# A change to a kernel

A Trainium2 kernel in Tile. Each change is traced through the code before it is run; then its result is given, and at the end why.

## The inputs

The reference program's inputs, by name, type and shape:

~~~text
x: float32 [8, 384, 32, 32]
L0_conv_norm_w: float32 [384]
L0_conv_in_proj_w: float32 [768, 384]
L0_conv_conv1d_w: float32 [384, 4]
L0_conv_conv1d_b: float32 [384]
L0_conv_x_proj_w: float32 [56, 384]
L0_conv_dt_proj_w: float32 [384, 24]
L0_conv_dt_proj_b: float32 [384]
L0_conv_A_log: float32 [384, 16]
L0_conv_D_param: float32 [384]
L0_conv_out_proj_w: float32 [384, 384]
L0_conv_scale_mod: float32 [1]
L0_conv_dw_w: float32 [384, 3, 3]
L0_conv_dw_b: float32 [384]
L0_conv_res_scale: float32 [1]
L1_attn_Wq: float32 [384, 64]
L1_attn_Wk: float32 [384, 64]
L1_attn_Wv: float32 [384, 384]
L1_ffn_c_fc_1: float32 [1536, 32]
L1_ffn_c_fc_2: float32 [1, 12]
L1_ffn_c_proj_1: float32 [32, 1536]
L1_ffn_c_proj_2: float32 [12, 1]
~~~

## The kernel

This version passes the check below. Parts that the changes do not touch are left out, as marked.

~~~python
import math
from contextlib import ExitStack
import concourse.bass as bass
import concourse.tile as tile
from concourse import mybir
from concourse._compat import with_exitstack
from concourse.masks import make_causal_mask, make_identity
F32 = mybir.dt.float32
AF = mybir.ActivationFunctionType
ALU = mybir.AluOpType
AX = mybir.AxisListType
P = 128
HB = 512
STEPS = [(1, 1), (1, 0), (0, 0), (0, 1)]
POOL_C = (1, 4, 7)
TMP, SIDE = 5, 5
REPS = 1
RUSH = 3.0
START, LATER = -40.0, -8.0
class _Op:
    __slots__ = (
        "eng", "call", "args", "kw", "due", "rush", "seq", "cost", "tail", "bytes", "table", "batch", "tiles", "rank",
        "succ", "left", "ready", "preds", "issued",
    )
class _Engine:
    def __init__(self, plan, name, real):
        self._plan, self._name, self._real = plan, name, real
    def __getattr__(self, method):
        def record(*args, **kw):
            self._plan.add(self._name, getattr(self._real, method), method, args, kw)
        return record
class Plan:
    SETS = {
# ... lines 34 to 36 left out
    SWITCH = 1.3
    LOOSE = ("w", "tmp", "side")
    HURRY = 16.0
    PATIENCE = 3.0
    HOP = 0.15
    RATE = 260e3
    LAND = 2.2
    AHEAD = 9.0
    FAR = 1 << 24
# ... lines 46 to 58 left out
    def tile(self, pool, shape, tag, bufs=1):
        if tag not in self.slots:
            self.slots[tag] = [
                pool.tile(shape, F32, tag=f"{tag}{i}", name=f"{tag}_{i}") for i in range(bufs)
            ]
        like = self.slots[tag][0]
        pattern, size = [], 1
        for n in reversed(shape[1:]):
            pattern.insert(0, (size, n))
            size *= n
        pattern.insert(0, (like.ap[0][0], shape[0]))
        self.tags.append(tag)
        return bass.AP(like.tensor, like.offset + (len(self.tags) - 1) * self.FAR, pattern)
    def _bind(self, t):
        if not isinstance(t, bass.AP) or t.offset < self.FAR:
            return t
        tile, off = divmod(t.offset, self.FAR)
        return bass.AP(self.slots[self.tags[tile]][self.slot[tile]].tensor, off, t.ap)
    def add(self, eng, call, method, args, kw):
        op = _Op()
        op.eng, op.call, op.args, op.kw = eng, call, args, kw
        op.due, op.rush, op.seq = self.due, self.rush, len(self.ops)
        outs = [args[0]] + [v for k, v in kw.items() if k == "accum_out"]
# ... lines 82 to 85 left out
        op.tail, op.bytes = self.HOP, 0
        op.table, op.batch = None, self.batch
        if method == "dma_start":
            op.bytes = math.prod(outs[0].shape) * 4
            op.cost = 0.45 if eng == "sync" else 1.0
        elif eng == "tensor":
            once = kw.get("is_transpose") or method == "transpose"
            narrow = outs[0].shape[0] <= 32
            low = ins[0].shape[0] <= 32
            op.cost = (1.3 if once or low else 0.95 if narrow else 2.0) * max(n, 64) / 1e3
            op.tail += 0.2
        elif eng == "vector":
            scan = method == "tensor_tensor_scan"
            op.cost = 0.14 + (2.09 if scan else 1.04) * n / 1e3
            if method == "scalar_tensor_tensor":
                op.cost += 0.06
            if method in ("tensor_copy", "bn_aggr"):
                op.cost = 0.16
        elif eng == "scalar":
            aps = sum(1 for k, v in kw.items() if k in ("scale", "bias") and isinstance(v, bass.AP))
# ... lines 106 to 110 left out
        self.ops.append(op)
    def spread(self, gen, a, e):
        marks = [len(self.ops)]
        for _ in gen:
            marks.append(len(self.ops))
        if marks[-1] < len(self.ops):
            marks.append(len(self.ops))
        k = len(marks) - 1
        for i in range(k):
            for op in self.ops[marks[i] : marks[i + 1]]:
                op.due = a + (e - a) * i / k
    def _span(self, t):
        dims = list(t.ap)
        tile, off = divmod(t.offset, self.FAR)
        if t.space != bass.MemoryType.DRAM:
            off %= self.slots[self.tags[tile]][0].ap[0][0] if tile else dims[0][0]
            dims = dims[1:]
        lo = off + sum(min(0, s * (c - 1)) for s, c in dims)
        hi = off + sum(max(0, s * (c - 1)) for s, c in dims) + 1
        return tile, lo, hi
# ... lines 131 to 170 left out
    def order(self):
# ... lines 172 to 181 left out
        table, kept = None, 0.0
# ... lines 183 to 194 left out
        def closed(name):
            for op in life[name]:
                if not all(o.issued or name in o.tiles for o in op.preds):
                    return False
                for t in op.tiles:
                    if t != name and t not in self.slot:
                        tag = tag_of[t]
                        if queue[tag][0] != t or not free[tag]:
                            return False
            return True
        def at(op):
            t = op.ready
            for name in op.tiles:
                if name in self.slot:
                    continue
                tag = tag_of[name]
                if not free[tag]:
                    return None
                if queue[tag][0] != name and not (tag in self.LOOSE and closed(name)):
                    return None
                t = max(t, min(free[tag])[0])
            if op.table not in (None, table) and batches.get(batch):
                t = max(t, kept + self.PATIENCE)
            return t
# ... lines 219 to 267 left out
    def issue(self):
        table = None
        with self.tc.manual_schedule():
            for op in self.order():
                if op.table is not None and op.table != table:
                    table = op.table
                    self.nc.scalar.preload_act_table_set(table)
                args = [self._bind(v) for v in op.args]
                op.call(*args, **{k: self._bind(v) for k, v in op.kw.items()})
# ... lines 277 to 297 left out
):
    nc = tc.nc
    NB, C, H, W = x.shape
    L = H * W
    NC = C // P
    NS = a_log.shape[1]
    R = dt_wT.shape[0]
    NX = xp_wT.shape[1]
    NJ = cp1T.shape[1]
    NI = C // NJ
    NF = cp1T.shape[0] // P
    NG = P // NJ
    CG = 16
    NE = P // CG
    SG = NS // NE
    NQ = 4
    NU = C // (NQ * CG)
    NT = HB // P
    HR = HB // W
    const = ctx.enter_context(tc.tile_pool(name="const", bufs=1))
    l0 = ctx.enter_context(tc.tile_pool(name="l0", bufs=1))
    l1 = ctx.enter_context(tc.tile_pool(name="l1", bufs=1))
    dram = ctx.enter_context(tc.tile_pool(name="dram", bufs=1, space=bass.MemoryType.DRAM))
    ps_y = ctx.enter_context(tc.tile_pool(name="ps_y", bufs=1, space=bass.MemoryType.PSUM))
    ps_b = ctx.enter_context(tc.tile_pool(name="ps_b", bufs=1, space=bass.MemoryType.PSUM))
    ps_w = ctx.enter_context(tc.tile_pool(name="ps_w", bufs=1, space=bass.MemoryType.PSUM))
    rota = ["w"]
    def bank():
        rota.append(rota.pop(0))
        if rota[-1] == "w":
            return plan.tile(ps_w, [P, HB], "w", 2)
        return plan.tile(ps_b, [P, HB], rota[-1])
    xv = x.rearrange("b (cc p) h w -> b p cc (h w)", p=P)
    ov = out.rearrange("b (cc p) h w -> b cc p (h w)", p=P)
    plan = Plan(nc, tc)
    ident = const.tile([P, P], F32, name="ident")
    make_identity(nc, ident)
    ones = const.tile([P, P], F32, name="ones")
    nc.vector.memset(ones, 1.0)
    eps = const.tile([P, 2], F32, name="eps")
    nc.vector.memset(eps[:, 0:1], 1e-6)
    nc.vector.memset(eps[:, 1:2], 1e-5)
    cmask = const.tile([P, P], F32, name="cmask")
    make_causal_mask(nc, cmask, -1e30)
    def weight(shape, nm):
        return plan.tile(const, shape, nm)
    def load(src, shape, nm, eng=plan.sync):
        t = weight(shape, nm)
        eng.dma_start(t, src)
        return t
    plan.due = START
    vec = load(vecs, [P, 5, NC], "vec")
    v_norm, v_cb, v_dtb, v_d, v_dwb = (vec[:, i] for i in range(5))
    plan.due = START + 0.2
    win = load(in_wT[:, :C].rearrange("(cc p) e -> p cc e", p=P), [P, NC, C], "win")
    xp = load(xp_wT.rearrange("(cc p) e -> p cc e", p=P), [P, NC, NX], "xp")
    dtw = load(dt_wT, [R, C], "dtw")
    xps = weight([P, NC, NX], "xps")
    plan.vector.tensor_copy(xps[:, :, :R], xp[:, :, :R])
    for w in range(2):
        cols = slice(R + w * NS, R + (w + 1) * NS)
        for cc in range(NC):
            plan.vector.tensor_copy(
                xps[:, cc, cols].rearrange("p (n g) -> p n g", g=SG),
                xp[:, cc, cols].rearrange("p (g n) -> p n g", g=SG),
            )
    KT = conv1d_w.shape[1]
    BC = P // KT
    cw = weight([P, 2, C // BC], "cw")
    taps = conv1d_w.rearrange("(i c) k -> c k i", c=BC)
    for k in range(KT):
        plan.gpsimd.dma_start(cw[k::KT, 0], taps[:, k])
        plan.gpsimd.dma_start(cw[k::KT, 1], taps[:, KT - 1 - k])
    same = weight([P, BC], "same")
    plan.vector.reduce_sum(same, ident.rearrange("p (c k) -> p c k", k=KT), axis=AX.X)
    cwt = weight([P, 2, C // BC, BC], "cwt")
    for d in (1, 0):
        for i in range(C // BC):
            plan.vector.tensor_scalar_mul(cwt[:, d, i], same, cw[:, d, i : i + 1])
    UP = KT - 1
    up = plan.tile(dram, [C, L + 2 * UP], "up")
    none = weight([P, NC, UP], "none")
    plan.vector.memset(none, 0.0)
    for at in (0, L + UP):
        plan.gpsimd.dma_start(
            up[:, at : at + UP].rearrange("(cc p) t -> p cc t", p=P), none
        )
    nega = weight([P, C // CG, SG], "nega")
    logs = a_log.rearrange("(j c q) n -> j q c n", c=CG, q=NQ)
    for j in range(C // CG // NQ):
        for q in range(NQ):
            for g in range(SG):
                plan.gpsimd.dma_start(
                    nega[:, j * NQ + q, g : g + 1], logs[j, q, :, g * NE : (g + 1) * NE]
                )
    negf = nega.rearrange("p j g -> p (j g)")
    plan.scalar.activation(negf, negf, AF.Exp)
    plan.vector.tensor_scalar_mul(negf, negf, -1.0)
    ddiag = weight([P, NC, P], "ddiag")
    turn = "p (r q) -> p q r"
    for cc in range(NC):
# ... lines 399 to 408 left out
    plan.due = LATER
    row_sb = load(row.to_broadcast([P, row.shape[1]]), [P, row.shape[1]], "row_sb")
    rs = row_sb[:, 1:2]
    c2 = row_sb[:, 2 : 2 + NI]
    cp2 = row_sb[:, 2 + NI : 2 + 2 * NI]
    gs = weight([P, 2], "gs")
    plan.vector.tensor_mul(gs[:, 0:1], row_sb[:, 0:1], rs)
    plan.vector.tensor_scalar_mul(gs[:, 1:2], rs, 0.5)
    gsc, hrs = gs[:, 0:1], gs[:, 1:2]
    dww = load(dw_w.rearrange("(cc p) kh kw -> p cc (kh kw)", p=P), [P, NC, 9], "dww")
    raw = plan.tile(l0, [P, NQ, HB], "hs", 5).rearrange("p q t -> p (q t)")[:, : NC * C]
    raw = raw.rearrange("p (cc e) -> p cc e", cc=NC)
    plan.sync.dma_start(raw, in_wT[:, C:].rearrange("(cc p) e -> p cc e", p=P))
    wz = weight([P, NC, C], "wz")
    for cc in range(NC):
        for m in range(NC):
            cols = slice(m * P, (m + 1) * P)
            plan.gpsimd.tensor_copy(
                wz[:, cc, cols].rearrange("p (q r) -> p q r", q=NQ),
                raw[:, cc, cols].rearrange(turn, q=NQ),
            )
    wout = weight([P, NC, C], "wout")
    for cc in range(NC):
# ... lines 432 to 443 left out
    K = wq.shape[1]
    for nm, w in (("wqs", wq), ("wks", wk)):
# ... lines 446 to 448 left out
        for cc in range(NC):
# ... lines 450 to 468 left out
    carry = weight([P, NU * SG, NQ], "carry")
    xn_t, z_t = {}, {}
    def tmp():
        return plan.tile(l0, [P, HB], "tmp", TMP)
    def load_x(b, h):
        xt = [tmp() for _ in range(NC)]
        for cc in range(NC):
            plan.sync.dma_start(xt[cc], xv[b, :, cc, h * HB : (h + 1) * HB])
        return xt
    def norm_in(b, h):
        xt = load_x(b, h)
        yield
        if b not in xn_t:
            xn_t[b] = plan.tile(l0, [P, NC, L], "xn")
        xn = xn_t[b]
        cols = slice(h * HB, (h + 1) * HB)
        ms = bank()
        for cc in range(NC):
            plan.scalar.square(xn[:, cc, cols], xt[cc])
            plan.tensor.matmul(ms, ones, xn[:, cc, cols], start=cc == 0, stop=cc == NC - 1)
        plan.scalar.activation(ms, ms, AF.Ln, bias=eps[:, 0:1], scale=1.0 / C)
        plan.scalar.activation(ms, ms, AF.Exp, scale=-0.5)
        for cc in range(NC):
            plan.vector.scalar_tensor_tensor(
                xn[:, cc, cols], xt[cc], v_norm[:, cc : cc + 1], ms, ALU.mult, ALU.mult
            )
        yield
        for m in range(NC):
            pu = bank()
            for cc in range(NC):
                plan.tensor.matmul(
                    pu, win[:, cc, m * P : (m + 1) * P], xn[:, cc, cols],
                    start=cc == 0, stop=cc == NC - 1,
                )
            u = tmp()
            plan.scalar.copy(u, pu)
            plan.sync.dma_start(up[m * P : (m + 1) * P, UP + h * HB : UP + (h + 1) * HB], u)
            yield
    sg_t = {}
    def conv(b, h):
        xn = xn_t[b]
        for cc in range(NC):
            img = xn[:, cc].rearrange("p (h w) -> p h w", w=W)
            cols = slice(h * HB, (h + 1) * HB)
            pc = bank()
            sv = pc.rearrange("p (h w) -> p h w", w=W)
            plan.scalar.activation(
                pc, xn[:, cc, cols], AF.Identity,
                bias=v_dwb[:, cc : cc + 1], scale=dww[:, cc, 4:5],
            )
            for k in (0, 1, 2, 3, 5, 6, 7, 8):
                dy, dx = k // 3 - 1, k % 3 - 1
                r0, r1 = max(h * HR, -dy), min((h + 1) * HR, H - dy)
                c0, c1 = max(0, -dx), min(W, W - dx)
                o = sv[:, r0 - h * HR : r1 - h * HR, c0:c1]
                plan.vector.scalar_tensor_tensor(
                    o, img[:, r0 + dy : r1 + dy, c0 + dx : c1 + dx],
                    dww[:, cc, k : k + 1], o, ALU.mult, ALU.add,
                )
            sg = sg_t[b, h, cc] = tmp()
            plan.scalar.copy(sg, pc)
            yield
    lx_t, zs_t = {}, {}
    def local(b, h):
        cols = slice(h * HB, (h + 1) * HB)
        lx = lx_t[b, h] = plan.tile(dram, [C, HB], "lx", 4)
        for cc in range(NC):
            xt = tmp()
            plan.sync.dma_start(xt, xv[b, :, cc, cols])
            sg = sg_t[b, h, cc]
            plan.scalar.activation(sg, sg, AF.Identity, bias=hrs, scale=hrs)
            plan.gpsimd.tensor_mul(sg, sg, xn_t[b][:, cc, cols])
            plan.gpsimd.tensor_add(xt, xt, sg)
            plan.sync.dma_start(lx[cc * P : (cc + 1) * P], xt)
            yield
    def gate(b, h):
        z = z_t[b, h] = plan.tile(l0, [P, NC, HB], "uc", 2)
        for m in range(NC):
            pz = bank()
            for cc in range(NC):
                plan.tensor.matmul(
                    pz, wz[:, cc, m * P : (m + 1) * P],
                    xn_t[b][:, cc, h * HB : (h + 1) * HB],
                    start=cc == 0, stop=cc == NC - 1,
                )
            plan.scalar.copy(z[:, m], pz)
            yield
    def keep_gate(b, h):
        zs = zs_t[b, h] = plan.tile(dram, [P, NC, HB], "zs", 4)
        plan.sync.dma_start(zs, z_t[b, h])
    uc_t, prep_t = {}, {}
    def conv_tokens(b, h, dirs):
        a, e = (0 if 0 in dirs else UP), HB + (UP if 1 in dirs else 0)
        for d in dirs:
            uc_t[b, STEPS.index((d, h))] = plan.tile(l0, [P, NC, HB], "uc", 2)
        for cc in range(NC):
            rep = plan.tile(l0, [P, P // BC, HB + UP], "rep", REPS)
            for i in range(P // BC):
                row = up[cc * P + i * BC : cc * P + (i + 1) * BC]
                src = bass.AP(
                    row.tensor, row.offset + h * HB + a, [row.ap[0], (1, KT), (1, e - a)]
                )
                plan.sync.dma_start(rep[:, i, a:e], src)
            yield
            for d in dirs:
                pc = bank()
                for i in range(P // BC):
                    plan.tensor.matmul(
                        pc[i * BC : (i + 1) * BC], cwt[:, d, cc * (P // BC) + i],
                        rep[:, i, d * UP : d * UP + HB],
                        start=True, stop=True, skip_group_check=True,
                    )
                plan.scalar.activation(
                    uc_t[b, STEPS.index((d, h))][:, cc], pc, AF.Identity,
                    bias=v_cb[:, cc : cc + 1],
                )
            yield
    def prepare(b, si):
        uc = uc_t[b, si]
        ud = plan.tile(dram, [C, HB], "ud", 8)
        for cc in range(NC):
            plan.sync.dma_start(ud[cc * P : (cc + 1) * P], uc[:, cc])
        px = bank()
        for cc in range(NC):
            plan.tensor.matmul(px[:NX], xps[:, cc], uc[:, cc], start=cc == 0, stop=cc == NC - 1)
        xd = plan.tile(l0, [NX, HB], "xd")
        plan.scalar.copy(xd, px[:NX])
        bd = plan.tile(dram, [2 * NS, HB], "bd", 8)
        plan.sync.dma_start(bd, xd[R:])
        yield
        kept = [plan.tile(dram, [NC * 2 * CG, NQ * HB], nm, 8) for nm in ("dd", "db")]
        for cc in range(NC):
            pd = bank()
            plan.tensor.matmul(pd, dtw[:, cc * P : (cc + 1) * P], xd[:R], start=True, stop=True)
            sp, dl = tmp(), tmp()
            bias = v_dtb[:, cc : cc + 1]
            plan.scalar.activation(sp, pd, AF.Abs, bias=bias)
            plan.scalar.activation(dl, pd, AF.Relu, bias=bias)
            plan.scalar.activation(sp, sp, AF.Exp, scale=-1.0)
            plan.scalar.activation(sp, sp, AF.Ln, bias=ones[:, 0:1])
            plan.gpsimd.tensor_add(dl, dl, sp)
            plan.gpsimd.tensor_mul(uc[:, cc], uc[:, cc], dl)
            for kd, t in zip(kept, (dl, uc[:, cc])):
                rows = kd[cc * 2 * CG : (cc + 1) * 2 * CG]
                plan.sync.dma_start(rows.rearrange("r (q t) -> (r q) t", q=NQ), t)
            yield
        prep_t[b, si] = (ud, bd, *kept)
    y_t = {}
    def side():
        return plan.tile(l0, [P, HB], "side", SIDE)
    def scan(b, si):
        d, h = STEPS[si]
        ud, bd, dd, db = prep_t[b, si]
        save, restore = si in (0, 2), si in (1, 3)
        n_u = NU * SG
        t0 = (4 * b + si) * n_u
        br = []
        for g in range(SG):
            plan.due = t0 + g - 4.0
            br.append(plan.tile(l0, [P, HB], "br", 3))
            plan.sync.dma_start(
                br[g], bd[g:NS:SG].unsqueeze(0).to_broadcast([CG, NE, HB])
            )
        plan.due = t0 - 1.5
        cr = plan.tile(l0, [P, SG, HB], "cr")
        rows = bd[NS:].rearrange("(n g) t -> n (g t)", g=SG)
# ... lines 635 to 639 left out
        for g in range(SG):
            plan.due = t0 + g - 0.3
            cb.append(plan.tile(ps_b, [P, HB], "cb", SG))
            plan.scalar.copy(cb[g], cr[:, g])
        for k in range(n_u):
# ... lines 645 to 647 left out
            if g == 0:
                rows = slice(q * CG, (q + 1) * CG)
                wide = [CG, NE, NQ * HB]
                plan.due = t - 3.6
                du = plan.tile(l0, [P, NQ, HB], "hs", 5)
                plan.sync.dma_start(
                    du.rearrange("p q t -> p (q t)"), db[rows].unsqueeze(1).to_broadcast(wide)
                )
                plan.due = t - 3.4
                dl = []
                for i in range(0, NQ, 2):
                    dl.append(plan.tile(l0, [P, 2, HB], "dl", 3))
                    plan.sync.dma_start(
                        dl[-1].rearrange("p q t -> p (q t)"),
                        dd[rows, i * HB : (i + 2) * HB].unsqueeze(1).to_broadcast([CG, NE, 2 * HB]),
                    )
                if part == 0:
                    plan.due = t - 2.0
                    ut = side()
                    plan.sync.dma_start(ut, ud[cc * P : (cc + 1) * P])
                    if si >= 2:
                        y0 = side()
                        plan.sync.dma_start(y0, y_t[b, h, cc])
                    plan.due, plan.rush = t + 0.5, RUSH
                    y = plan.tile(ps_y, [P, HB], "y")
                    plan.tensor.matmul(y, ddiag[:, cc], ut, start=True, stop=False,
                                       skip_group_check=True)
                    if si >= 2:
                        plan.tensor.matmul(y, ident, y0, start=False, stop=False,
                                           skip_group_check=True)
                    plan.rush = 0.0
            plan.due = t - 1.5
            hs = du if g == SG - 1 else plan.tile(l0, [P, NQ, HB], "hs", 5)
            plan.gpsimd.tensor_mul(hs, du, br[g].unsqueeze(1).to_broadcast([P, NQ, HB]))
            for i in range(NQ):
                j = (2 * cc + part) * NQ + i
                plan.due = t + (-0.8, -0.6, -0.4, 0.01)[i]
                da = plan.tile(ps_b, [P, HB], "da", 3)
                plan.scalar.activation(da, dl[i // 2][:, i % 2], AF.Exp, scale=nega[:, j, g : g + 1])
                plan.due = t + 0.18 * i
                o, a = hs[:, i], da
                if d:
                    o, a = o[:, ::-1], a[:, ::-1]
                init = carry[:, k, i : i + 1] if restore else 0.0
                plan.vector.tensor_tensor_scan(o, a, o, init, ALU.mult, ALU.add)
            if save:
                plan.due, plan.rush = t + 0.6, RUSH
# ... lines 695 to 709 left out
            if done:
                if si < 2:
# ... lines 712 to 715 left out
                    y_t[b, h, cc] = plan.tile(dram, [P, HB], "yd", 8)
# ... lines 717 to 731 left out
        for cc in range(NC):
# ... lines 733 to 750 left out
    def token_norm(t1, ti0):
        mv = plan.tile(l1, [P, NT, 2], "mv")
        for i in range(NT):
            st = plan.tile(l1, [P, nc.vector.BN_STATS_DIM], "st", 2)
            plan.vector.bn_stats(st, t1[:, ti0 + i])
            plan.vector.bn_aggr(mv[:, i], st)
        nrm = plan.tile(l1, [P, 2, NT], "nrm", 2)
        plan.scalar.activation(nrm[:, 0], mv[:, :, 1], AF.Ln, bias=eps[:, 1:2])
        plan.scalar.activation(nrm[:, 0], nrm[:, 0], AF.Exp, scale=-0.5)
        plan.gpsimd.tensor_scalar_mul(nrm[:, 1], mv[:, :, 0], -1.0)
        plan.gpsimd.tensor_mul(nrm[:, 1], nrm[:, 1], nrm[:, 0])
        return nrm
    def normed(t1, ti0, nrm, i):
        xt = plan.tile(l1, [P, C], "xt", 2)
        plan.scalar.activation(
            xt, t1[:, ti0 + i], AF.Identity,
            scale=nrm[:, 0, i : i + 1], bias=nrm[:, 1, i : i + 1],
        )
        return xt
    kv_t = {}
    def attention(b, hh, t1):
        if b not in kv_t:
            kv_t[b] = (
                plan.tile(l1, [P, L], "k"),
                plan.tile(l1, [P, L // P, C], "v"),
            )
        k_all, v_all = kv_t[b]
        half = slice(hh * HB, (hh + 1) * HB)
        nrm = token_norm(t1, hh * NT)
        yield
        xT = plan.tile(l1, [P, NF, HB // 2], "gl").rearrange("p f t -> p (f t)")
# ... lines 782 to 796 left out
        def turned(w, nm):
            dst = plan.tile(l1, [P, HB], "q")
            pq = bank()
            for cc in range(NC):
                plan.tensor.matmul(pq, w[:, cc], xT[:, cc], start=cc == 0, stop=cc == NC - 1)
            plan.vector.tensor_mul(dst, pq, cs)
            return dst
# ... lines 804 to 806 left out
        plan.tensor.matmul(pk, fold, kp, start=True, stop=True)
# ... lines 808 to 820 left out
        for i in range(NT):
# ... lines 822 to 824 left out
            sm = plan.tile(l1, [P, 8], "sm", 2)
            scores = []
            for g, (s0, s1) in enumerate(spans):
# ... lines 828 to 833 left out
                if diag:
                    plan.tensor.matmul(
                        pg[:, s1 - s0 - P : s1 - s0], ident, cmask, start=False, stop=True
                    )
                plan.vector.reduce_max(sm[:, g : g + 1], pg[:, : s1 - s0], axis=AX.X)
                scores.append(pg)
            if ng == 2:
                plan.vector.reduce_max(sm[:, 3:4], sm[:, 0:2], axis=AX.X)
            top = sm[:, 3:4] if ng == 2 else sm[:, 0:1]
            plan.vector.tensor_scalar_mul(sm[:, 2:3], top, -sscale)
            pr = plan.tile(l1, [P, L], "p", 2)
            for g, (s0, s1) in enumerate(spans):
                plan.scalar.activation(
                    pr[:, s0:s1], scores[g][:, : s1 - s0], AF.Exp,
                    bias=sm[:, 2:3], scale=sscale, accum_out=sm[:, 4 + g : 5 + g],
                )
            yield
            total = sm[:, 4:5]
            if ng == 2:
                total = sm[:, 7:8]
                plan.vector.reduce_sum(total, sm[:, 4:6], axis=AX.X)
            plan.vector.reciprocal(sm[:, 6:7], total)
            pT = plan.tile(l1, [P, L], "p", 2)
            for s0, s1 in spans:
                pg = bank()
                for s in range(s0, s1, P):
                    plan.tensor.transpose(pg[:, s - s0 : s - s0 + P], pr[:, s : s + P], ident)
                plan.scalar.copy(pT[:, s0:s1], pg[:, : s1 - s0])
            yield
            pa = bank()
            for j in range(ti + 1):
                plan.tensor.matmul(
                    pa[:, :C], pT[:, j * P : (j + 1) * P], v_all[:, j],
                    start=j == 0, stop=j == ti,
                )
            plan.vector.scalar_tensor_tensor(
                t1[:, ti], pa[:, :C], sm[:, 6:7], t1[:, ti], ALU.mult, ALU.add
            )
            yield
    def feed_forward(b, hh, t1, direct=False):
        nrm = token_norm(t1, hh * NT)
        yield
        xr = plan.tile(l1, [P, NT, NJ], "xr")
# ... lines 877 to 881 left out
        px = bank()
        for i in range(NT):
            for g in range(2):
                plan.tensor.matmul(
                    px[g * NJ : (g + 1) * NJ, i * P : (i + 1) * P], xr[:, i], ident,
                    start=True, stop=True, skip_group_check=True,
                )
        xrT = plan.tile(l1, [P, HB], "q")[: 2 * NJ]
        plan.scalar.copy(xrT, px[: 2 * NJ])
        yield
        ob = plan.tile(l1, [P, L], "p", 2)[:, :HB]
        FT = HB // 2
        for t0 in range(0, HB, FT):
            gl = plan.tile(l1, [P, NF, FT], "gl")
# ... lines 896 to 927 left out
        for cc in range(NC):
# ... lines 929 to 942 left out
            yield
    def activated(at, silus, tanhs=()):
        plan.due, plan.batch = at, ("silu", at)
        for t in silus:
            f = t.rearrange("p a b -> p (a b)")
            plan.scalar.activation(f, f, AF.Silu)
        for sg in tanhs:
            plan.scalar.activation(sg, sg, AF.Tanh, scale=0.5)
        plan.batch = None
    def local_branch(b, h, a, e):
        plan.spread(gate(b, h), a, a + 0.4 * (e - a))
        plan.spread(conv(b, h), a + 0.15 * (e - a), a + 0.85 * (e - a))
        m = a + 0.86 * (e - a)
        activated(m, [z_t[b, h]], [sg_t[b, h, cc] for cc in range(NC)])
        plan.due = m + 0.01
        keep_gate(b, h)
        plan.spread(local(b, h), m + 0.02, e)
    LAST = 12.0
    PER = 4 * NU * SG
    for b in range(NB):
        B = b * PER
        if b == 0:
            plan.spread(norm_in(b, 1), START + 0.1, START + 2)
            plan.spread(conv_tokens(b, 1, (1,)), START + 2.1, START + 4)
            activated(START + 4, [uc_t[b, 0]])
            plan.spread(prepare(b, 0), START + 4.1, START + 6)
            plan.spread(norm_in(b, 0), START + 6.1, START + 8)
            plan.spread(conv_tokens(b, 0, (1, 0)), START + 8.1, START + 10)
            activated(START + 10, [uc_t[b, 1], uc_t[b, 2]])
            plan.spread(prepare(b, 1), 1, 4)
            plan.spread(prepare(b, 2), 4, 7)
            plan.spread(conv_tokens(b, 1, (0,)), 7, 10)
            activated(10, [uc_t[b, 3]])
            plan.spread(prepare(b, 3), 10.1, 14)
            local_branch(b, 0, 14, 20)
            local_branch(b, 1, 20, 25)
        else:
            first, rate = (25.0, 0.47) if b == 1 else (B - PER, 1.0)
            def at(v):
                return first + rate * v
            plan.spread(norm_in(b, 1), at(2), at(7))
            plan.spread(norm_in(b, 0), at(7), at(12))
            plan.spread(conv_tokens(b, 1, (1, 0)), at(12), at(16))
            activated(at(16), [uc_t[b, 0], uc_t[b, 3]])
            plan.spread(prepare(b, 0), at(16.1), at(19))
            plan.spread(prepare(b, 3), at(19), at(22))
            plan.spread(conv_tokens(b, 0, (1, 0)), at(22), at(26))
            activated(at(26), [uc_t[b, 1], uc_t[b, 2]])
            plan.spread(prepare(b, 1), at(26.1), at(29))
            plan.spread(prepare(b, 2), at(29), at(32))
            local_branch(b, 0, at(33), at(40))
            local_branch(b, 1, at(40), at(47))
        last = b == NB - 1
        t1 = plan.tile(l1, [P, L // P, C], "t1")
        for si, (d, h) in enumerate(STEPS):
            e = B + (si + 1) * NU * SG
            scan(b, si)
            if si >= 2:
                if last and si == 3:
# ... lines 1002 to 1021 left out
def _arrays(i):
    import numpy as np
    a = {k: np.asarray(v) for k, v in i.items()}
    C = a["x"].shape[1]
    L = a["x"].shape[2] * a["x"].shape[3]
    K = a["L1_attn_Wq"].shape[1]
    NJ = a["L1_ffn_c_fc_1"].shape[1]
    def channels(name):
        return a[name].reshape(-1, 128).T
# ... lines 1031 to 1037 left out
    rows = [a[n].reshape(-1) for n in (
        "L0_conv_scale_mod", "L0_conv_res_scale", "L1_ffn_c_fc_2", "L1_ffn_c_proj_2",
    )]
# ... lines 1041 to 1059 left out
def kernel(**inputs):
# ... lines 1061 to 1067 left out
    for name, a in _arrays(inputs).items():
        a = _np.ascontiguousarray(a)
        arrays[f"in_{name}_dram"] = a
        args.append(
            nc.dram_tensor(
# ... lines 1073 to 1075 left out
    args.append(
        nc.dram_tensor(
# ... lines 1078 to 1085 left out
~~~

## The check

Each version is built for the chip and then run in the instruction-level simulator with its race detector on. The run must end, and the outputs must be finite and agree with the reference within bounds. A version can fail by a data race, a semaphore race, a deadlock, NaN or inf, wrong values, a read of memory that it has not written, or a refusal by the build. The simulator fills memory that was never written with NaN and refuses most reads of bytes that still belong to an earlier tile. Tile gives a tile its slot at its first write; tiles of one tag take their slots in the order in which the code first writes them, while other ready work may be reordered; a deadlock over slots is found when the kernel is built.

## Change 1, to the kernel above

~~~diff
--- before.py
+++ after.py
@@ -13,8 +13,8 @@
 HB = 512
 STEPS = [(1, 1), (1, 0), (0, 0), (0, 1)]
 POOL_C = (1, 4, 7)
-TMP, SIDE = 5, 5
-REPS = 1
+TMP, SIDE = 5, 4
+REPS = 4
 RUSH = 3.0
 START, LATER = -40.0, -8.0
 class _Op:
@@ -91,8 +91,9 @@
         elif eng == "tensor":
             once = kw.get("is_transpose") or method == "transpose"
             narrow = outs[0].shape[0] <= 32
+            half = outs[0].shape[0] <= 64
             low = ins[0].shape[0] <= 32
-            op.cost = (1.3 if once or low else 0.95 if narrow else 2.0) * max(n, 64) / 1e3
+            op.cost = (1.3 if once or low or half and not narrow else 0.95 if narrow else 2.0) * max(n, 64) / 1e3
             op.tail += 0.2
         elif eng == "vector":
             scan = method == "tensor_tensor_scan"
@@ -350,9 +351,14 @@
     v_norm, v_cb, v_dtb, v_d, v_dwb = (vec[:, i] for i in range(5))
     plan.due = START + 0.2
     win = load(in_wT[:, :C].rearrange("(cc p) e -> p cc e", p=P), [P, NC, C], "win")
-    xp = load(xp_wT.rearrange("(cc p) e -> p cc e", p=P), [P, NC, NX], "xp")
-    dtw = load(dt_wT, [R, C], "dtw")
-    xps = weight([P, NC, NX], "xps")
+    xp = plan.tile(l0, [P, HB], "tmp", TMP)[:, : NC * NX].rearrange("p (cc e) -> p cc e", cc=NC)
+    plan.sync.dma_start(xp, xp_wT.rearrange("(cc p) e -> p cc e", p=P))
+    HP = P // 2
+    dtw = weight([HP + R, C], "dtw")
+    for d in range(2):
+        plan.sync.dma_start(dtw[d * HP : d * HP + R], dt_wT)
+    xps = weight([P, NC, HP], "xps")
+    plan.vector.memset(xps, 0.0)
     plan.vector.tensor_copy(xps[:, :, :R], xp[:, :, :R])
     for w in range(2):
         cols = slice(R + w * NS, R + (w + 1) * NS)
@@ -376,11 +382,14 @@
             plan.vector.tensor_scalar_mul(cwt[:, d, i], same, cw[:, d, i : i + 1])
     UP = KT - 1
     up = plan.tile(dram, [C, L + 2 * UP], "up")
-    none = weight([P, NC, UP], "none")
+    WP = W + 1
+    XP = 1 + (H + 2) * WP
+    xq = plan.tile(dram, [C, XP], "xq")
+    none = weight([P, NC, WP + 1], "none")
     plan.vector.memset(none, 0.0)
-    for at in (0, L + UP):
+    for to, at, n in ((up, 0, UP), (up, L + UP, UP), (xq, 0, WP + 1), (xq, XP - WP, WP)):
         plan.gpsimd.dma_start(
-            up[:, at : at + UP].rearrange("(cc p) t -> p cc t", p=P), none
+            to[:, at : at + n].rearrange("(cc p) t -> p cc t", p=P), none[:, :, :n]
         )
     nega = weight([P, C // CG, SG], "nega")
     logs = a_log.rearrange("(j c q) n -> j q c n", c=CG, q=NQ)
@@ -415,7 +424,19 @@
     plan.vector.tensor_mul(gs[:, 0:1], row_sb[:, 0:1], rs)
     plan.vector.tensor_scalar_mul(gs[:, 1:2], rs, 0.5)
     gsc, hrs = gs[:, 0:1], gs[:, 1:2]
-    dww = load(dw_w.rearrange("(cc p) kh kw -> p cc (kh kw)", p=P), [P, NC, 9], "dww")
+    KW = dw_w.shape[2]
+    ci = weight([KW * BC, KW, C // BC], "ci")
+    for k in range(KW):
+        for r in range(KW):
+            plan.sync.dma_start(ci[k::KW, r], dw_w[:, r, k].rearrange("(i c) -> c i", c=BC))
+    alike = weight([KW * BC, BC], "alike")
+    plan.vector.reduce_sum(
+        alike, ident[: KW * BC, : KW * BC].rearrange("p (c k) -> p c k", k=KW), axis=AX.X
+    )
+    cit = weight([KW * BC, KW, C // BC, BC], "cit")
+    for r in range(KW):
+        for i in range(C // BC):
+            plan.vector.tensor_scalar_mul(cit[:, r, i], alike, ci[:, r, i : i + 1])
     raw = plan.tile(l0, [P, NQ, HB], "hs", 5).rearrange("p q t -> p (q t)")[:, : NC * C]
     raw = raw.rearrange("p (cc e) -> p cc e", cc=NC)
     plan.sync.dma_start(raw, in_wT[:, C:].rearrange("(cc p) e -> p cc e", p=P))
@@ -475,29 +496,41 @@
         for cc in range(NC):
             plan.sync.dma_start(xt[cc], xv[b, :, cc, h * HB : (h + 1) * HB])
         return xt
+    def xn_of(b, h):
+        return xn_t[b][:, :, h * HR : (h + 1) * HR, :W]
     def norm_in(b, h):
         xt = load_x(b, h)
         yield
         if b not in xn_t:
-            xn_t[b] = plan.tile(l0, [P, NC, L], "xn")
-        xn = xn_t[b]
-        cols = slice(h * HB, (h + 1) * HB)
+            xn_t[b] = plan.tile(l0, [P, NC, H, WP], "xn")
+        xn = xn_of(b, h)
         ms = bank()
-        for cc in range(NC):
-            plan.scalar.square(xn[:, cc, cols], xt[cc])
-            plan.tensor.matmul(ms, ones, xn[:, cc, cols], start=cc == 0, stop=cc == NC - 1)
+        msi = ms.rearrange("p (r w) -> p r w", w=W)
+        for cc in range(NC):
+            plan.scalar.square(xn[:, cc], xt[cc].rearrange("p (r w) -> p r w", w=W))
+            plan.tensor.matmul(msi, ones, xn[:, cc], start=cc == 0, stop=cc == NC - 1)
         plan.scalar.activation(ms, ms, AF.Ln, bias=eps[:, 0:1], scale=1.0 / C)
         plan.scalar.activation(ms, ms, AF.Exp, scale=-0.5)
         for cc in range(NC):
             plan.vector.scalar_tensor_tensor(
-                xn[:, cc, cols], xt[cc], v_norm[:, cc : cc + 1], ms, ALU.mult, ALU.mult
+                xn[:, cc], xt[cc].rearrange("p (r w) -> p r w", w=W), v_norm[:, cc : cc + 1],
+                msi, ALU.mult, ALU.mult,
+            )
+        padded = xn_t[b][:, :, h * HR : (h + 1) * HR]
+        plan.vector.memset(padded[:, :, :, W:], 0.0)
+        at = 1 + (h * HR + 1) * WP
+        for cc in range(NC):
+            plan.sync.dma_start(
+                xq[cc * P : (cc + 1) * P, at : at + HR * WP],
+                padded[:, cc].rearrange("p r w -> p (r w)"),
             )
         yield
         for m in range(NC):
             pu = bank()
             for cc in range(NC):
                 plan.tensor.matmul(
-                    pu, win[:, cc, m * P : (m + 1) * P], xn[:, cc, cols],
+                    pu.rearrange("p (r w) -> p r w", w=W),
+                    win[:, cc, m * P : (m + 1) * P], xn[:, cc],
                     start=cc == 0, stop=cc == NC - 1,
                 )
             u = tmp()
@@ -506,27 +539,28 @@
             yield
     sg_t = {}
     def conv(b, h):
-        xn = xn_t[b]
-        for cc in range(NC):
-            img = xn[:, cc].rearrange("p (h w) -> p h w", w=W)
-            cols = slice(h * HB, (h + 1) * HB)
+        for cc in range(NC):
+            rep = []
+            for i in range(P // BC):
+                rep.append(reps()[: KW * BC, : (HR + KW - 1) * WP])
+                row = xq[cc * P + i * BC : cc * P + (i + 1) * BC]
+                src = bass.AP(
+                    row.tensor, row.offset + h * HR * WP,
+                    [row.ap[0], (1, KW), (1, (HR + KW - 1) * WP - 1)],
+                )
+                plan.sync.dma_start(rep[-1][:, : (HR + KW - 1) * WP - 1], src)
+            yield
             pc = bank()
-            sv = pc.rearrange("p (h w) -> p h w", w=W)
-            plan.scalar.activation(
-                pc, xn[:, cc, cols], AF.Identity,
-                bias=v_dwb[:, cc : cc + 1], scale=dww[:, cc, 4:5],
-            )
-            for k in (0, 1, 2, 3, 5, 6, 7, 8):
-                dy, dx = k // 3 - 1, k % 3 - 1
-                r0, r1 = max(h * HR, -dy), min((h + 1) * HR, H - dy)
-                c0, c1 = max(0, -dx), min(W, W - dx)
-                o = sv[:, r0 - h * HR : r1 - h * HR, c0:c1]
-                plan.vector.scalar_tensor_tensor(
-                    o, img[:, r0 + dy : r1 + dy, c0 + dx : c1 + dx],
-                    dww[:, cc, k : k + 1], o, ALU.mult, ALU.add,
-                )
+            for r in range(KW):
+                for i in range(P // BC):
+                    img = rep[i].rearrange("p (r w) -> p r w", w=WP)
+                    plan.tensor.matmul(
+                        pc[i * BC : (i + 1) * BC].rearrange("p (r w) -> p r w", w=W),
+                        cit[:, r, cc * (P // BC) + i], img[:, r : r + HR, :W],
+                        start=r == 0, stop=r == KW - 1, skip_group_check=True,
+                    )
             sg = sg_t[b, h, cc] = tmp()
-            plan.scalar.copy(sg, pc)
+            plan.scalar.activation(sg, pc, AF.Identity, bias=v_dwb[:, cc : cc + 1])
             yield
     lx_t, zs_t = {}, {}
     def local(b, h):
@@ -537,7 +571,8 @@
             plan.sync.dma_start(xt, xv[b, :, cc, cols])
             sg = sg_t[b, h, cc]
             plan.scalar.activation(sg, sg, AF.Identity, bias=hrs, scale=hrs)
-            plan.gpsimd.tensor_mul(sg, sg, xn_t[b][:, cc, cols])
+            sgi = sg.rearrange("p (r w) -> p r w", w=W)
+            plan.gpsimd.tensor_mul(sgi, sgi, xn_of(b, h)[:, cc])
             plan.gpsimd.tensor_add(xt, xt, sg)
             plan.sync.dma_start(lx[cc * P : (cc + 1) * P], xt)
             yield
@@ -547,8 +582,8 @@
             pz = bank()
             for cc in range(NC):
                 plan.tensor.matmul(
-                    pz, wz[:, cc, m * P : (m + 1) * P],
-                    xn_t[b][:, cc, h * HB : (h + 1) * HB],
+                    pz.rearrange("p (r w) -> p r w", w=W),
+                    wz[:, cc, m * P : (m + 1) * P], xn_of(b, h)[:, cc],
                     start=cc == 0, stop=cc == NC - 1,
                 )
             plan.scalar.copy(z[:, m], pz)
@@ -557,25 +592,28 @@
         zs = zs_t[b, h] = plan.tile(dram, [P, NC, HB], "zs", 4)
         plan.sync.dma_start(zs, z_t[b, h])
     uc_t, prep_t = {}, {}
+    def reps():
+        return plan.tile(l0, [P, (HR + KW - 1) * WP], "rep", REPS)
     def conv_tokens(b, h, dirs):
         a, e = (0 if 0 in dirs else UP), HB + (UP if 1 in dirs else 0)
         for d in dirs:
             uc_t[b, STEPS.index((d, h))] = plan.tile(l0, [P, NC, HB], "uc", 2)
         for cc in range(NC):
-            rep = plan.tile(l0, [P, P // BC, HB + UP], "rep", REPS)
+            rep = []
             for i in range(P // BC):
+                rep.append(reps())
                 row = up[cc * P + i * BC : cc * P + (i + 1) * BC]
                 src = bass.AP(
                     row.tensor, row.offset + h * HB + a, [row.ap[0], (1, KT), (1, e - a)]
                 )
-                plan.sync.dma_start(rep[:, i, a:e], src)
+                plan.sync.dma_start(rep[i][:, a:e], src)
             yield
             for d in dirs:
                 pc = bank()
                 for i in range(P // BC):
                     plan.tensor.matmul(
                         pc[i * BC : (i + 1) * BC], cwt[:, d, cc * (P // BC) + i],
-                        rep[:, i, d * UP : d * UP + HB],
+                        rep[i][:, d * UP : d * UP + HB],
                         start=True, stop=True, skip_group_check=True,
                     )
                 plan.scalar.activation(
@@ -583,23 +621,35 @@
                     bias=v_cb[:, cc : cc + 1],
                 )
             yield
-    def prepare(b, si):
-        uc = uc_t[b, si]
-        ud = plan.tile(dram, [C, HB], "ud", 8)
-        for cc in range(NC):
-            plan.sync.dma_start(ud[cc * P : (cc + 1) * P], uc[:, cc])
+    ud_t = {}
+    def prepare(b, h, together=True):
+        steps = [STEPS.index((d, h)) for d in (1, 0)]
         px = bank()
         for cc in range(NC):
-            plan.tensor.matmul(px[:NX], xps[:, cc], uc[:, cc], start=cc == 0, stop=cc == NC - 1)
-        xd = plan.tile(l0, [NX, HB], "xd")
-        plan.scalar.copy(xd, px[:NX])
-        bd = plan.tile(dram, [2 * NS, HB], "bd", 8)
-        plan.sync.dma_start(bd, xd[R:])
+            for i, si in enumerate(steps):
+                plan.tensor.matmul(
+                    px[i * HP : (i + 1) * HP], xps[:, cc], uc_t[b, si][:, cc],
+                    start=cc == 0, stop=cc == NC - 1, skip_group_check=True,
+                )
+        xd = plan.tile(l0, [P, HB], "xd")
+        plan.scalar.copy(xd, px)
+        kept = []
+        for i, si in enumerate(steps):
+            bd = plan.tile(dram, [2 * NS, HB], "bd", 8)
+            plan.sync.dma_start(bd, xd[i * HP + R : i * HP + NX])
+            kept.append(
+                [plan.tile(dram, [NC * 2 * CG, NQ * HB], nm, 8) for nm in ("dd", "db")]
+            )
+            prep_t[b, si] = (bd, *kept[i])
         yield
-        kept = [plan.tile(dram, [NC * 2 * CG, NQ * HB], nm, 8) for nm in ("dd", "db")]
-        for cc in range(NC):
+        def rates(i, cc):
             pd = bank()
-            plan.tensor.matmul(pd, dtw[:, cc * P : (cc + 1) * P], xd[:R], start=True, stop=True)
+            plan.tensor.matmul(
+                pd, dtw[i * HP : i * HP + R, cc * P : (cc + 1) * P], xd[i * HP : i * HP + R],
+                start=True, stop=True,
+            )
+            return pd
+        def store(i, cc, pd):
             sp, dl = tmp(), tmp()
             bias = v_dtb[:, cc : cc + 1]
             plan.scalar.activation(sp, pd, AF.Abs, bias=bias)
@@ -607,18 +657,34 @@
             plan.scalar.activation(sp, sp, AF.Exp, scale=-1.0)
             plan.scalar.activation(sp, sp, AF.Ln, bias=ones[:, 0:1])
             plan.gpsimd.tensor_add(dl, dl, sp)
-            plan.gpsimd.tensor_mul(uc[:, cc], uc[:, cc], dl)
-            for kd, t in zip(kept, (dl, uc[:, cc])):
+            plan.gpsimd.tensor_mul(sp, uc_t[b, steps[i]][:, cc], dl)
+            for kd, t in zip(kept[i], (dl, sp)):
                 rows = kd[cc * 2 * CG : (cc + 1) * 2 * CG]
                 plan.sync.dma_start(rows.rearrange("r (q t) -> (r q) t", q=NQ), t)
-            yield
-        prep_t[b, si] = (ud, bd, *kept)
+        if together:
+            for cc in range(NC):
+                pds = [rates(i, cc) for i in range(2)]
+                for i in range(2):
+                    store(i, cc, pds[i])
+                yield
+        else:
+            for i in range(2):
+                for cc in range(NC):
+                    store(i, cc, rates(i, cc))
+                yield
+        ud = ud_t[b, h] = plan.tile(dram, [C, HB], "ud", 4)
+        u2 = uc_t[b, steps[0]]
+        for cc in range(NC):
+            plan.gpsimd.tensor_add(u2[:, cc], u2[:, cc], uc_t[b, steps[1]][:, cc])
+            plan.sync.dma_start(ud[cc * P : (cc + 1) * P], u2[:, cc])
+        yield
     y_t = {}
     def side():
         return plan.tile(l0, [P, HB], "side", SIDE)
     def scan(b, si):
         d, h = STEPS[si]
-        ud, bd, dd, db = prep_t[b, si]
+        bd, dd, db = prep_t[b, si]
+        ud = ud_t[b, h]
         save, restore = si in (0, 2), si in (1, 3)
         n_u = NU * SG
         t0 = (4 * b + si) * n_u
@@ -655,26 +721,22 @@
                 )
                 plan.due = t - 3.4
                 dl = []
-                for i in range(0, NQ, 2):
-                    dl.append(plan.tile(l0, [P, 2, HB], "dl", 3))
+                for i in range(NQ):
+                    dl.append(plan.tile(l0, [P, HB], "dl", 5))
                     plan.sync.dma_start(
-                        dl[-1].rearrange("p q t -> p (q t)"),
-                        dd[rows, i * HB : (i + 2) * HB].unsqueeze(1).to_broadcast([CG, NE, 2 * HB]),
+                        dl[-1],
+                        dd[rows, i * HB : (i + 1) * HB].unsqueeze(1).to_broadcast([CG, NE, HB]),
                     )
                 if part == 0:
                     plan.due = t - 2.0
                     ut = side()
-                    plan.sync.dma_start(ut, ud[cc * P : (cc + 1) * P])
-                    if si >= 2:
-                        y0 = side()
-                        plan.sync.dma_start(y0, y_t[b, h, cc])
+                    plan.sync.dma_start(
+                        ut, y_t[b, h, cc] if si >= 2 else ud[cc * P : (cc + 1) * P]
+                    )
                     plan.due, plan.rush = t + 0.5, RUSH
                     y = plan.tile(ps_y, [P, HB], "y")
-                    plan.tensor.matmul(y, ddiag[:, cc], ut, start=True, stop=False,
-                                       skip_group_check=True)
-                    if si >= 2:
-                        plan.tensor.matmul(y, ident, y0, start=False, stop=False,
-                                           skip_group_check=True)
+                    plan.tensor.matmul(y, ident if si >= 2 else ddiag[:, cc], ut, start=True,
+                                       stop=False, skip_group_check=True)
                     plan.rush = 0.0
             plan.due = t - 1.5
             hs = du if g == SG - 1 else plan.tile(l0, [P, NQ, HB], "hs", 5)
@@ -683,7 +745,7 @@
                 j = (2 * cc + part) * NQ + i
                 plan.due = t + (-0.8, -0.6, -0.4, 0.01)[i]
                 da = plan.tile(ps_b, [P, HB], "da", 3)
-                plan.scalar.activation(da, dl[i // 2][:, i % 2], AF.Exp, scale=nega[:, j, g : g + 1])
+                plan.scalar.activation(da, dl[i], AF.Exp, scale=nega[:, j, g : g + 1])
                 plan.due = t + 0.18 * i
                 o, a = hs[:, i], da
                 if d:
@@ -841,10 +903,11 @@
                 plan.vector.reduce_max(sm[:, 3:4], sm[:, 0:2], axis=AX.X)
             top = sm[:, 3:4] if ng == 2 else sm[:, 0:1]
             plan.vector.tensor_scalar_mul(sm[:, 2:3], top, -sscale)
-            pr = plan.tile(l1, [P, L], "p", 2)
+            pr = []
             for g, (s0, s1) in enumerate(spans):
+                pr.append(plan.tile(l1, [P, HB], "p", 3))
                 plan.scalar.activation(
-                    pr[:, s0:s1], scores[g][:, : s1 - s0], AF.Exp,
+                    pr[g][:, : s1 - s0], scores[g][:, : s1 - s0], AF.Exp,
                     bias=sm[:, 2:3], scale=sscale, accum_out=sm[:, 4 + g : 5 + g],
                 )
             yield
@@ -853,17 +916,20 @@
                 total = sm[:, 7:8]
                 plan.vector.reduce_sum(total, sm[:, 4:6], axis=AX.X)
             plan.vector.reciprocal(sm[:, 6:7], total)
-            pT = plan.tile(l1, [P, L], "p", 2)
-            for s0, s1 in spans:
+            pT = []
+            for g, (s0, s1) in enumerate(spans):
                 pg = bank()
                 for s in range(s0, s1, P):
-                    plan.tensor.transpose(pg[:, s - s0 : s - s0 + P], pr[:, s : s + P], ident)
-                plan.scalar.copy(pT[:, s0:s1], pg[:, : s1 - s0])
+                    plan.tensor.transpose(
+                        pg[:, s - s0 : s - s0 + P], pr[g][:, s - s0 : s - s0 + P], ident
+                    )
+                pT.append(plan.tile(l1, [P, HB], "p", 3))
+                plan.scalar.copy(pT[g][:, : s1 - s0], pg[:, : s1 - s0])
             yield
             pa = bank()
             for j in range(ti + 1):
                 plan.tensor.matmul(
-                    pa[:, :C], pT[:, j * P : (j + 1) * P], v_all[:, j],
+                    pa[:, :C], pT[j // NT][:, j % NT * P : (j % NT + 1) * P], v_all[:, j],
                     start=j == 0, stop=j == ti,
                 )
             plan.vector.scalar_tensor_tensor(
@@ -889,7 +955,7 @@
         xrT = plan.tile(l1, [P, HB], "q")[: 2 * NJ]
         plan.scalar.copy(xrT, px[: 2 * NJ])
         yield
-        ob = plan.tile(l1, [P, L], "p", 2)[:, :HB]
+        ob = plan.tile(l1, [P, HB], "p", 3)
         FT = HB // 2
         for t0 in range(0, HB, FT):
             gl = plan.tile(l1, [P, NF, FT], "gl")
@@ -963,33 +1029,27 @@
         B = b * PER
         if b == 0:
             plan.spread(norm_in(b, 1), START + 0.1, START + 2)
-            plan.spread(conv_tokens(b, 1, (1,)), START + 2.1, START + 4)
-            activated(START + 4, [uc_t[b, 0]])
-            plan.spread(prepare(b, 0), START + 4.1, START + 6)
+            plan.spread(conv_tokens(b, 1, (1, 0)), START + 2.1, START + 4)
+            activated(START + 4, [uc_t[b, 0], uc_t[b, 3]])
+            plan.spread(prepare(b, 1, False), START + 4.1, START + 6)
             plan.spread(norm_in(b, 0), START + 6.1, START + 8)
             plan.spread(conv_tokens(b, 0, (1, 0)), START + 8.1, START + 10)
             activated(START + 10, [uc_t[b, 1], uc_t[b, 2]])
-            plan.spread(prepare(b, 1), 1, 4)
-            plan.spread(prepare(b, 2), 4, 7)
-            plan.spread(conv_tokens(b, 1, (0,)), 7, 10)
-            activated(10, [uc_t[b, 3]])
-            plan.spread(prepare(b, 3), 10.1, 14)
-            local_branch(b, 0, 14, 20)
-            local_branch(b, 1, 20, 25)
+            plan.spread(prepare(b, 0), 1, 7)
+            local_branch(b, 0, 12, 18)
+            local_branch(b, 1, 18, 23)
         else:
-            first, rate = (25.0, 0.47) if b == 1 else (B - PER, 1.0)
+            first, rate = (23.0, 0.5) if b == 1 else (B - PER, 1.0)
             def at(v):
                 return first + rate * v
             plan.spread(norm_in(b, 1), at(2), at(7))
             plan.spread(norm_in(b, 0), at(7), at(12))
             plan.spread(conv_tokens(b, 1, (1, 0)), at(12), at(16))
             activated(at(16), [uc_t[b, 0], uc_t[b, 3]])
-            plan.spread(prepare(b, 0), at(16.1), at(19))
-            plan.spread(prepare(b, 3), at(19), at(22))
+            plan.spread(prepare(b, 1), at(16.1), at(22))
             plan.spread(conv_tokens(b, 0, (1, 0)), at(22), at(26))
             activated(at(26), [uc_t[b, 1], uc_t[b, 2]])
-            plan.spread(prepare(b, 1), at(26.1), at(29))
-            plan.spread(prepare(b, 2), at(29), at(32))
+            plan.spread(prepare(b, 0), at(26.1), at(32))
             local_branch(b, 0, at(33), at(40))
             local_branch(b, 1, at(40), at(47))
         last = b == NB - 1
~~~

### Trace

1. Hunks in order.
 - Constants: SIDE 4, REPS 4. `half` only alters a cost estimate.
 - `xp` moves to tag "tmp". `dtw` becomes [HP+R, C] with two copies. `xps` becomes [P, NC, 64] with a memset.
 - A DRAM tile `xq` [C, XP] is added, and `none` widens.
 - `dww` gives way to `ci`, `alike`, `cit`.
 - `xn` becomes [P, NC, H, WP]. `norm_in` also writes `xq`.
 - `conv` moves from VectorE to TensorE through tag "rep". `local` and `gate` read `xn_of`.
 - `conv_tokens` uses four separate "rep" tiles.
 - `prepare` handles both directions, with `px` halves and a summed `ud`.
 - `scan` has four "dl" tiles and one matmul to open `y`.
 - `attention` and `ob` use tag "p" with [P, HB], 3 slots.
 - The schedule at the end follows.

2. Sizes. With HB=512 and two halves, L=1024; take H=W=32, so HR=16. `j = (2 * cc + part) * NQ + i` with NQ·CG=64 agrees with C=384, NC=3. KT=4 and BC=32 fit the tap layout. NS=16, R=24, NX=56 are used below; `_arrays` is partly left out. WP=33, XP=1+34·33=1123.

3. Is `xq` fully written? Pads are [0,34) and [1090,1123). The image write starts at `1 + (h * HR + 1) * WP`: h=0 gives [34,562), h=1 gives [562,1090). There is no hole and no overlap. The 33rd column comes from `plan.vector.memset(padded[:, :, :, W:], 0.0)`, before the DMA of `padded[:, cc]`. The other 32 columns come from `scalar_tensor_tensor`. `none[:, :, :n]` is at most 34 wide, and `none` has WP+1=34.

4. Does the convolution index the right pixel? `rep` partition c·3+k, column j holds xq[c, h·528+k+j]. The matmul reads j=(r+y)·33+w, so the element is (16h+y+r)·33+w+k. Pixel (Y,X) sits at (Y+1)·33+X+1, so Y=16h+y+r-1 and X=w+k-1. That is the 3×3 tap (r,k) with zero borders; X=-1 lands on the preceding row's pad. First trip h=0, r=k=0: index 0, a zero. Last trip h=1: DMA maximum 528+2+592=1122, inside 1123. The largest column read is 17·33+31=592, and the DMA writes 0..592. Column 593 is unwritten but never read, because the slice is `:W`.

5. Weights: `ci[k::KW, r]` puts tap (r,k) of channel i·32+c at row c·3+k. `alike` is 1 where p//3 equals the column, from `ident[:96,:96]`, so `cit[:, r, i]` is [96,32] and block diagonal. `cc * (P // BC) + i` selects channel block 0..11. The bias `v_dwb` is added once, at evacuation. Values match the removed code.

6. Do interleaved accumulation groups in `pc` destroy each other? For r=0, i=0..3 each starts on 32 partitions at 32i, then r=1,2 accumulate. The Trainium skill, under "PSUM — Partial Sum Buffer", states that groups in different quadrants of one bank are independent, which `pc[i * BC : (i + 1) * BC]` provides. All four start at SBUF partition 0, so they share a row position; differing column tiles may share a bank.

7. `px` has two groups, partitions 0–63 and 64–127: again disjoint quadrants. `xps` is 64 wide; columns 56–63 are zero from the memset, so every row of `px` is written before `scalar.copy(xd, px)`. `bd` takes `xd[i*64+24 : i*64+56]`, 32 rows. In `rates`, both operands start at 0 or at 64 with 24 rows. The skill's TensorE page requires starts at 0/32/64/96 and a match; both hold. `dtw` rows 24–63 are unwritten and unread. Could the two row positions write one bank together? `pds` are two separate tiles, and two live PSUM tiles do not share a bank.

8. `prepare` values: `sp` goes through Abs, Exp, Ln, is added to `dl`, then is overwritten by uc·dl, so `uc` stays u. Only after every `store` is `u2` increased by the other direction and sent to `ud`. The order of reads before that write follows from the same tile being accessed. h=1 gives steps [0,3], h=0 gives [1,2], matching `activated`. `prep_t` holds (bd, dd, db), which `scan` unpacks in that order.

9. `y`: formerly D·u per direction plus y0 for si≥2. Now si<2 adds D·(u1+u2), and si≥2 opens with `ident` times y0. The sum over both directions is unchanged. `ud_t[b, h]` and `y_t[b, h, cc]` share h across si pairs (0,3) and (1,2). Exactly one `start=True` matmul opens each bank.

10. Slots, run serially.
 - rep: each cc takes four, all consumed by its matmuls before the next cc; four exist. `conv_tokens` now always has dirs (1,0), so it writes columns 0..514 and reads at most 3+512.
 - dl: four live over both g, five slots.
 - p with ng=2: pr0, pr1, pT0 fill three. pT1 needs pr0's slot, and pr0's transposes are coded before it. The next pr0 takes pr1's slot; the next pr1 waits for `pa`, earlier in the code.
 - uc: two per `conv_tokens`, freed by `prepare`, then two `z`.
 - tmp: `xp` is dead after the `xps` copies; `sg`×3 plus `xt` or sp/dl stays within five.
 - side: one fewer tile per cc for si≥2 matches 5→4; the remaining users in `scan` are partly left out.

11. `pT[j // NT]` and `j % NT` assume spans split at 512. The line setting `spans` is left out; the bank limit and `ng == 2` agree with it. Each span fits [P, HB].

12. Space: `cit` +4608, `rep` 8240→9504, `xn` +384, other small items about -40. Against these, side, dl and p each give back 2048 bytes. The net is about 0.1 KiB more per partition.

13. Do later batches overwrite `xq` under a reader? Batch 0's `conv` calls precede batch 1's `norm_in` in the code, and both access the same tracked DRAM tile, as conv's source keeps `row.tensor`. Both halves are normalised before the first `conv`, so row 16 exists for h=0.

14. Legality: the changed GpSimd compute lines touch `sg`, `xn`, `uc`, `sp`, `dl`, all SBUF. VectorE's changed `scalar_tensor_tensor` has one PSUM input, `msi`. The `ci` loads use 4-byte elements with a strided source on sync; that is slow, but the descriptor count (384 elements each) is far below the 65,535 limit.

15. No fault stands on the printed lines. The riskiest new access is the overlapping read of `xq` into `rep`, closed by the exact tiling [0,34),[34,562),[562,1090),[1090,1123) and by reads ending at column 592. Residual risk lies in the unseen users of "side" and "p". The forecast is a pass.

Verdict before the run: it passes the check (chance of passing: 80 in 100).

### Result

The version produced NaN or inf.

~~~text
NonfiniteError: up_0_102 has 192 nan elements, 0.2912621359223301%
~~~

## Trying a fix

`up_0_102` is the DRAM tile `up`; 192 elements at 0.29126 percent make an access of 65,920, that is 32·4·515: one "rep" load of `conv_tokens` with both directions, so `a` = 0 and `e` = 515. Batch 0 runs `norm_in(b, 1)`, then `conv_tokens(b, 1, (1, 0))`, and only then `norm_in(b, 0)`. At h=1 the load reads columns 512 + k + j. Half 1 fills 515..1026 and the pad 1027..1029, but columns 512..514 belong to half 0 and are unwritten. They are met 3 + 2 + 1 + 0 times over k, so 6·32 = 192. The line that widened `(1,)` to `(1, 0)` set it off; step 13 checks this order only for `xq`. A repair must write half 0 first. Moving that `norm_in` forward keeps the joint `prepare`. The later batches already have this order.

~~~diff
--- before.py
+++ after.py
@@ -1030,8 +1030,8 @@
         if b == 0:
             plan.spread(norm_in(b, 1), START + 0.1, START + 2)
-            plan.spread(conv_tokens(b, 1, (1, 0)), START + 2.1, START + 4)
-            activated(START + 4, [uc_t[b, 0], uc_t[b, 3]])
-            plan.spread(prepare(b, 1, False), START + 4.1, START + 6)
-            plan.spread(norm_in(b, 0), START + 6.1, START + 8)
+            plan.spread(norm_in(b, 0), START + 2.1, START + 4)
+            plan.spread(conv_tokens(b, 1, (1, 0)), START + 4.1, START + 6)
+            activated(START + 6, [uc_t[b, 0], uc_t[b, 3]])
+            plan.spread(prepare(b, 1, False), START + 6.1, START + 8)
             plan.spread(conv_tokens(b, 0, (1, 0)), START + 8.1, START + 10)
             activated(START + 10, [uc_t[b, 1], uc_t[b, 2]])
~~~

Both halves of `up` are now written in code before any load that crosses column 515, and the dependency on the `up` tile makes the load wait. No tile is added. The "tmp", "uc" and "rep" tiles are taken in the order that the later batches already use, so the slot counts stay the same. What remains is a second fault hidden behind the first, most likely in the fewer "side" slots or in lines left out. Chance of passing: 86 in 100.

The patched version passed the check.

The run confirms that writing half 0 first removes the NaN and that no second fault fails this check; the patched version was not run on a chip. This cures the fault. It gives up batch 0's early load of h=1 before `norm_in(b, 0)`, although direction 1 alone reads nothing that this call writes. Splitting that load by direction again is another place, at the cost of the joint call.

## Why change 1 failed

The code's own arithmetic decides the case: direction 0 is a causal convolution, so the first tokens of half 1 need the `UP` = 3 tokens before them, which the call of `norm_in` for half 0 writes. Tile orders a read after the writes coded before it and supplies none coded later. That `Plan.order` keeps the recorded order of such a write and read rests on lines left out; the passing run agrees with it.

Before the change, the early call passed `(1,)`, which starts at column 515, and `(0,)` ran after `norm_in(b, 0)`.

A chip would read whatever those DRAM bytes held, so direction 0's first three tokens of that half could be wrong (not run).

The trace in hindsight. Step 10 is where it was missed: "`conv_tokens` now always has dirs (1,0), so it writes columns 0..514 and reads at most 3+512." It counted slots and destination columns of `rep` but not the source columns of `up`, nor which earlier call writes them. Step 8 compared `steps` with `activated`, not with the `norm_in` calls before them. Step 13 asked whether both halves exist before a reader, but for `xq` only. Step 15 then named the `xq` read as the riskiest. Its "No fault stands on the printed lines" is false, since the source index and the order of the calls are both printed.

Running `row.offset + h * HB + a` with h=1, a=0 against the first column that the one earlier `norm_in` writes would have shown it. The patched version changes that order of calls and their due times, and passes.

The sums in steps 3 and 4 hold on recount.

To carry over. When a change widens a windowed read, merges it with another or moves it to an earlier place in a schedule, work out its first and last source index, halo included, and check that the calls before it have written all of that range.
